# A change to a kernel

A Trainium2 kernel in raw Bass. Each change is traced through the code before it is run; then its result is given, and at the end why.

## The inputs

From the reference program:

~~~python
kernel_name = 'mk_prb_d1_jaxref_r8_bfec6f'
_drawn_inputs = setup_inputs
def setup_inputs(seed: int=0):
    np.random.seed(seed)
    _w = jnp.asarray
    def _L0_attn_setup():
        import jax, jax.numpy as jnp
        import numpy as np
        HEAD_NUM = 16
        NEG_BIG = 1000000.0
        key = jax.random.key(seed)
        ks = jax.random.split(key, 5)
        E = 128
        B, S = (1, 512)
        x = jax.random.normal(ks[0], (B, S, E), dtype=jnp.float32)
        W1 = jax.random.normal(ks[1], (E, 3 * E), dtype=jnp.float32) * (1.0 / np.sqrt(E))
        b1 = jax.random.normal(ks[2], (3 * E,), dtype=jnp.float32) * 0.02
        Wp = jax.random.normal(ks[3], (E, E), dtype=jnp.float32) * (1.0 / np.sqrt(E))
        bp = jax.random.normal(ks[4], (E,), dtype=jnp.float32) * 0.02
        return {'x': x, 'W1': W1, 'b1': b1, 'Wp': Wp, 'bp': bp}
    _L0_attn_in = _L0_attn_setup()
    def _L0_ffn_setup():
        import jax, jax.numpy as jnp
        import numpy as np
        TOP_K = 2
        def _ffn(x, gw, uw, dw):
            return jax.nn.silu(x @ gw.T) * (x @ uw.T) @ dw.T
        key = jax.random.key(seed)
        ks = jax.random.split(key, 8)
        w = lambda k, shape: jax.random.normal(k, shape, jnp.float32) * 0.02
        return dict(x=jax.random.normal(ks[0], (4, 256, 128), jnp.float32), gate_w=w(ks[1], (8, 128)), expert_gate=w(ks[2], (8, 352, 128)), expert_up=w(ks[3], (8, 352, 128)), expert_down=w(ks[4], (8, 128, 352)), shared_gate=w(ks[5], (352, 128)), shared_up=w(ks[6], (352, 128)), shared_down=w(ks[7], (128, 352)))
    _L0_ffn_in = _L0_ffn_setup()
    _d = {'L0_attn_x': _L0_attn_in['x'], 'L0_attn_W1': _L0_attn_in['W1'], 'L0_attn_b1': _L0_attn_in['b1'], 'L0_attn_Wp': _L0_attn_in['Wp'], 'L0_attn_bp': _L0_attn_in['bp'], 'L0_ffn_gate_w': _L0_ffn_in['gate_w'], 'L0_ffn_expert_gate': _L0_ffn_in['expert_gate'], 'L0_ffn_expert_up': _L0_ffn_in['expert_up'], 'L0_ffn_expert_down': _L0_ffn_in['expert_down'], 'L0_ffn_shared_gate': _L0_ffn_in['shared_gate'], 'L0_ffn_shared_up': _L0_ffn_in['shared_up'], 'L0_ffn_shared_down': _L0_ffn_in['shared_down']}
    _x0 = _d['L0_attn_x']
    _d['L0_attn_x'] = jax.random.normal(jax.random.fold_in(jax.random.key(seed), 1), (8, 512, 128), dtype=_x0.dtype)
    del _x0
    return _d
def setup_inputs(seed=0):
    import zlib
    import numpy as np
    out = dict(_drawn_inputs(seed))
    spreads = {}
    factors = {'L0_attn_b1': 17.328,
     'L0_attn_bp': 15.961,
     'L0_ffn_gate_w': 8.0,
     'L0_ffn_expert_gate': 8.0,
     'L0_ffn_expert_up': 8.0,
     'L0_ffn_expert_down': 8.0,
     'L0_ffn_shared_gate': 5.959,
     'L0_ffn_shared_up': 5.908,
     'L0_ffn_shared_down': 5.937}
    for name, (base, spread) in spreads.items():
        noise = np.random.default_rng([zlib.crc32(name.encode()), seed]).standard_normal(out[name].shape)
        drawn = base * np.exp(spread * noise) if base else spread * noise
        out[name] = jnp.asarray(drawn.astype(out[name].dtype))
    for name, factor in factors.items():
        out[name] = (out[name] * factor).astype(out[name].dtype)
    return out
~~~

## The kernel

This version passes the check below. Parts that the changes do not touch are left out, as marked.

~~~python
from contextlib import ExitStack
import concourse.bass as bass
from concourse import mybir
F32 = mybir.dt.float32
F32R = mybir.dt.float32r
BF16 = mybir.dt.bfloat16
I32 = mybir.dt.int32
U32 = mybir.dt.uint32
ALU = mybir.AluOpType
ACT = mybir.ActivationFunctionType
AX = mybir.AxisListType
P = 128
E = 128
B, S = 8, 512
T = B * S
H = 16
D = E // H
NB = S // P
NT = T // P
HG = 4
NG = H // HG
NX = 8
F = 352
FC = 3
# ... lines 25 to 30 stand in the diff
EPS = 1e-5
NEG = -1.0e30
NU = 11
ST_KB = [0, 0, 0, 0, 1, 1, 1, 1, 2, 2, 3]
ST_HEADS = [[0], [1], [2], [3], [0], [1], [2], [3], [0, 1], [2, 3], [0, 1, 2, 3]]
MX_QB = [0, 1, 1, 2, 2, 2, 2, 3, 3, 3, 3]
# ... lines 37 to 40 left out
PRIME_AO, PRIME_T, PRIME_F, PRIME_ATOUT, PRIME_A = 1, 2, 1, 1, 1
PRIME_HID, PRIME_HIDT, PRIME_Y = 1, 2, 3
def attention_moe_kernel(nc, x, w_qkv, b_qkv, w_out, b_out, gate_w, e_gu, e_down, s_gu, s_down, out):
    x_tok = x.rearrange("b s e -> (b s) e")
# ... lines 45 to 52 stand in the diff
            return stack.enter_context(nc.sbuf_tensor(name, shape, dt))
        def ps(name, shape, stack=ctx):
            return stack.enter_context(nc.psum_tensor(name, shape, F32))
        def sem(name):
            return ctx.enter_context(nc.semaphore(name))
        ident = sb("ident", [P, P])
        ident_bf = sb("ident_bf", [P, P], BF16)
        mask_qk = sb("mask_qk", [P, HG, P], BF16)
        before = sb("before", [P, P], BF16)
# ... lines 62 to 65 left out
        wqkv = sb("wqkv", [P, 3, E])
        bqkv = sb("bqkv", [P, 3])
        wout = sb("wout", [P, E])
        bout = sb("bout", [P, 1])
        gate = sb("gate", [P, NX])
# ... lines 71 to 77 stand in the diff
        lg = sb("lg", [P, NT, NX])
        bn = sb("bn", [P, NT, 6])
        mv = sb("mv", [P, NT, 2])
        var = sb("var", [P, NT])
# ... lines 82 to 87 stand in the diff
        def batch_buffers(i):
            q_bd[i] = sb(f"q_bd{i}", [P, H, S], F32R, attn)
            k_st[i] = sb(f"k_st{i}", [P, NG, S], F32R, attn)
            v32[i] = sb(f"v32_{i}", [P, NB, H, 32], F32, attn)
        batch_buffers(0)
        q_hi = sb("q_hi", [P, S], F32R, attn)
        q_lo = sb("q_lo", [P, S], F32R, attn)
        k_hi = sb("k_hi", [P, S], F32R, attn)
        k_lo = sb("k_lo", [P, S], F32R, attn)
        vT = sb("vT", [P, S], F32, attn)
# ... lines 98 to 104 left out
        two = sb("two", [P, NT, NX // 4], F32, attn)
# ... lines 106 to 117 left out
        a_tok = sb("a_tok", [P, NB, E], F32, attn)
        a_T = sb("a_T", [P, S], F32, attn)
        neg_max = sb("neg_max", [P, NG, HG, NB], F32, attn)
        m_row = [sb(f"m_row{g}", [HG * NB, P], F32R, attn) for g in range(NG)]
        one_row = sb("one_row", [1, S], F32, attn)
        inv_sum = sb("inv_sum", [P, NB * HG], F32, attn)
        first = ExitStack()
        x_all = sb("x_all", [P, NT, E], F32, first)
        first.close()
        probs = sb("probs", [P, NU, S], F32, attn)
        attn.close()
        ffn = ExitStack()
# ... lines 130 to 139 stand in the diff
        hidT = [sb(f"hidT{i}", [P, FC, 2, P], F32, ffn) for i in range(2)]
        y_sb = [sb(f"y_sb{i}", [P, 2, E], F32, ffn) for i in range(2)]
        xn_hi = sb("xn_hi", [P, T], F32R, ffn)
        xn_lo = sb("xn_lo", [P, T], F32R, ffn)
        sgu_hi = sb("sgu_hi", [P, 2, F], F32R, ffn)
        sgu_lo = sb("sgu_lo", [P, 2, F], F32R, ffn)
        s_sig = sb("s_sig", [P, FC, S], F32, ffn)
        s_hid = [sb(f"s_hid{i}", [P, FC, S], F32, ffn) for i in range(2)]
        a_in = [sb(f"a_in{i}", [P, S], F32, ffn) for i in range(2)]
        x_in = [sb(f"x_in{i}", [P, NB, E], F32, ffn) for i in range(2)]
        resT = sb("resT", [P, S], F32, ffn)
        picked = [sb(f"picked{i}", [P, 2, NB, E], F32, ffn) for i in range(2)]
        o_sb = [sb(f"o_sb{i}", [P, NB, E], F32, ffn) for i in range(2)]
        ffn.close()
        bank = [ps(f"bank{i}", [P, S]) for i in range(8)]
# ... lines 155 to 157 left out
        x_ld = [sem(f"x_ld{i}") for i in range(4)]
        ones_ld = [sem(f"ones_ld{i}") for i in range(2)]
        egu_ld = [sem(f"egu_ld{i}") for i in range(2)]
        edn_ld, egu_high, egu_split, xg_split, shared_high, shared_split = (
            sem(n) for n in ("edn_ld", "egu_high", "egu_split", "xg_split", "shared_high", "shared_split"))
        w_early, w_late = sem("w_early"), sem("w_late")
        consts, cleared, ones_set = sem("consts"), sem("cleared"), sem("ones_set")
        fill_done = sem("fill_done")
        stats, std_done = sem("stats"), sem("std_done")
        vec_p, stat1, o_half = sem("vec_p"), sem("stat1"), sem("o_half")
        xn_done, xT_done, xnT_done = sem("xn_done"), sem("xT_done"), sem("xnT_done")
        lg_done, lg_kept = sem("lg_done"), sem("lg_kept")
# ... lines 170 to 176 stand in the diff
        v_proj, v_biased, v_tr, v_ready = sem("v_proj"), sem("v_biased"), sem("v_tr"), sem("v_ready")
        mx_done, red_done, st_done, exp_done = ([sem(f"{n}{u}") for u in range(NU)] for n in ("mx_done", "red_done", "st_done", "exp_done"))
        masked, av_done = ([sem(f"{n}{kb}") for kb in range(NB)] for n in ("masked", "av_done"))
        m_tr, m_ready = sem("m_tr"), sem("m_ready")
        m_ld = [sem(f"m_ld{g}") for g in range(NG)]
        av_out, t_done = sem("av_out"), sem("t_done")
        inv_done, a_done, f_done, aT_ready, aT_st = (sem(n) for n in ("inv_done", "a_done", "f_done", "aT_ready", "aT_st"))
        xg_ld = [sem(f"xg_ld{i}") for i in range(2)]
        y_st = [sem(f"y_st{i}") for i in range(2)]
        xg_tr, xgT_done, gu_done, sg_done, hid_done, hid_tr, hidT_done, y_done, y_out = (
            sem(n) for n in ("xg_tr", "xgT_done", "gu_done", "sg_done", "hid_done", "hid_tr", "hidT_done", "y_done", "y_out"))
        sgu_done, ssig_done, shid_done, res_done, res_out, o_tr, o_base, o_sum = (
            sem(n) for n in ("sgu_done", "ssig_done", "shid_done", "res_done", "res_out", "o_tr", "o_base", "o_sum"))
        a_ld, r_ld = ([sem(f"{n}{i}") for i in range(2)] for n in ("a_ld", "r_ld"))
        got = [sem(f"got{i}") for i in range(2)]
        o_st = [sem(f"o_st{i}") for i in range(2)]
        block = ctx.enter_context(nc.Block())
        def half(b, par, n):
            if isinstance(b, int):
                return (b + n) // 2
            return b[1] + (par + n) // 2
        def at(b, par):
            return b if isinstance(b, int) else 2 * b[1] + par
        def shift(t, par, d):
            if isinstance(t, int):
                return t + d, (t + d) % 2
            return ("r", t[1] + (par + d) // 2), (par + d) % 2
# ... lines 204 to 208 left out
        def _(sp):
# ... lines 210 to 223 left out
            def split_rows_out(b, par):
                n = at(b, par)
                for c, (hi, lo, rows, done) in enumerate(((q_hi, q_lo, q_rows, q_wr), (k_hi, k_lo, k_rows, k_wr))):
                    sp.wait_ge(qk_split, sp.snap(2 * n + c + 1))
# ... lines 228 to 230 left out
            def split_rows_in(b, par):
                n = at(b, par)
                sp.wait_ge(q_wr, sp.snap(48 * (n + 1)))
                sp.wait_ge(k_wr, sp.snap(48 * (n + 1)))
                for j in range(HG):
                    strip = slice(32 * j, 32 * j + 3 * D)
                    sp.dma_start(q_bd[par][strip, j:H:HG, :].bitcast(F32), loads_of(q_rows)[j]).then_inc(qk_ld[par], 16)
                    sp.dma_start(k_st[par][strip, :, :].bitcast(F32), loads_of(k_rows)[j]).then_inc(qk_ld[par], 16)
            def max_row_in(b, par, g):
                n = at(b, par)
                sp.wait_ge(m_ready, sp.snap(NG * n + g + 1))
                sp.dma_start(q_bd[par][P - 1:P, HG * g:HG * (g + 1), :].bitcast(F32), m_row[g][:].bitcast(F32)).then_inc(m_ld[g], 16)
# ... lines 243 to 253 stand in the diff
            sp.wait_ge(fill_done, 32)
            split_rows_in(1, 1)
            constant_rows(1)
            for g in range(1, NG - 1):
                max_row_in(0, 0, g)
            sp.dma_start(wout[:], w_out).then_inc(w_late, 16)
            sp.dma_start(bout[:], b_out).then_inc(w_late, 16)
            sp.dma_start(sgu[:], s_gu).then_inc(w_late, 16)
            sp.dma_start(sdn[:, 0:2, :], s_down[0:2 * P, :].rearrange("(c f) e -> f c e", f=P)).then_inc(w_late, 16)
            sp.dma_start(sdn[0:FR, 2, :], s_down[2 * P:F, :]).then_inc(w_late, 16)
            def attention(b, par, more, more2):
                n = at(b, par)
                nxt, _ = shift(b, par, 1)
                nxt2, _ = shift(b, par, 2)
# ... lines 268 to 270 left out
                if more2:
                    sp.wait_ge(qk_ld[1 - par], sp.snap(16 * 2 * HG * (half(b, par, 1) + 1)))
# ... lines 273 to 275 left out
                if more2:
                    sp.wait_ge(st_done[NU - 1], sp.snap(NG * (n + 1)))
# ... lines 278 to 281 left out
                sp.wait_ge(aT_ready, sp.snap(n + 1 + PRIME_ATOUT))
                sp.dma_start(att_T.rearrange("b e s -> (b e) s")[bass.ds(dst, E), :], a_T[:]).then_inc(aT_st, 16)
# ... lines 284 to 286 left out
            attention(B - 2, 0, True, False)
            sp.wait_ge(st_done[NU - 1], NG * (B - 1))
# ... lines 289 to 293 left out
            sp.dma_start(edn[0:FR, :, 2, :], e_down[:, 2 * P:F, :].rearrange("x f e -> f x e")).then_inc(edn_ld, 16)
            def pair_rows(t, n):
                start = sp.snap(n * PR) if not isinstance(n, int) else n * PR
                return t[bass.ds(start, PR), :].rearrange("(k p) e -> p k e", p=P)
            sp.wait_ge(scattered, 16 * 2 * NT)
# ... lines 299 to 319 stand in the diff
                sp.dma_start(a_in[par][:], att_T.rearrange("b e s -> (b e) s")[bass.ds(src, E), :]).then_inc(a_ld[par], 16)
            def residual_in(b, par):
# ... lines 322 to 327 stand in the diff
                sp.wait_ge(o_sum, sp.snap(n + 1))
                sp.dma_start(out_tok[bass.ds(tok, S), :].rearrange("(n p) e -> p n e", p=P), o_sb[par][:]).then_inc(o_st[par], 16)
# ... lines 330 to 346 stand in the diff
            pool.wait_ge(vec_p, 1)
            pool.affine_select(out=ident[:], in_=ident[:], compare_op=ALU.not_equal, fill=1.0, base=0,
                               pattern=[[-1, P]], channel_multiplier=1).then_inc(consts, 1)
            pool.wait_ge(consts, 1)
            pool.tensor_copy(ident_bf[:], ident[:]).then_inc(consts, 1)
# ... lines 352 to 354 left out
            pool.memset(q_bd[0][:].bitcast(F32), 0.0).then_inc(cleared, 1)
# ... lines 356 to 363 left out
            pool.affine_select(out=mask_qk[:], in_=mask_qk[:], compare_op=ALU.is_ge, fill=NEG, base=0,
                               pattern=[[0, HG], [-1, P]], channel_multiplier=1)
            pool.affine_select(out=before[:], in_=before[:], compare_op=ALU.is_ge, fill=0.0, base=-1,
                               pattern=[[1, P]], channel_multiplier=-1)
            for i in range(2):
                pool.memset(v32[i][:, :, :, D:D + 1], 1.0)
            pool.iota(expert_no[:], pattern=[[1, NX]], base=0, channel_multiplier=0, allow_small_or_imprecise_dtypes=True)
            pool.iota(tile_start[:], pattern=[[P, NTILE]], base=0, channel_multiplier=0,
                      allow_small_or_imprecise_dtypes=True).then_inc(consts, 1)
            pool.memset(q_bd[1][:].bitcast(F32), 0.0).then_inc(cleared, 1)
            each = [P, NT, NX]
            chain = [0]
            def link(ins):
                chain[0] += 1
                ins.then_inc(vec_r, 1)
                pool.wait_ge(vec_r, chain[0])
# ... lines 380 to 383 left out
            def mask_block(n, g, kb):
                first = ([0] + AV_UNITS)[kb]
                for u in range(first, AV_UNITS[kb]):
                    pool.wait_ge(exp_done[u], n * NG + g + 1)
                heads = len(ST_HEADS[first])
                w = S - kb * P
                diag = probs[:, first:AV_UNITS[kb], 0:heads * w].rearrange("p u (h w) -> p u h w", h=heads)[:, :, :, 0:P]
                pool.affine_select(out=diag, in_=diag, compare_op=ALU.is_ge, fill=0.0, base=0,
                                   pattern=[[0, HG // heads], [0, heads], [1, P]], channel_multiplier=-1).then_inc(masked[kb], 1)
            for kb in range(NB):
                mask_block(0, 0, kb)
            pool.wait_ge(base_ready, 1)
            link(pool.tensor_tensor(slot[:], rank[:, 0:NT, :], base_row[:, None, :].broadcast_to(each), ALU.add))
            for c in range(2):
# ... lines 398 to 407 stand in the diff
                for k in range(NG):
                    g = (k + 1) % NG
                    n = b if g else b + 1
# ... lines 411 to 440 stand in the diff
                pe.matmul(proj_bank[:], wqkv[:, c, :], xnT[:, bass.ds(n * S, S)], start=True, stop=True).then_inc(done, 1)
            def v_transposes(n):
                pe.wait_ge(v_biased, n + 1)
                for k in range(NB):
                    ins = pe.transpose(proj_bank[:, k * P:(k + 1) * P], vT[:, k * P:(k + 1) * P], ident[:])
                ins.then_inc(v_tr, 1)
            def max_unit(par, g, u, dst):
                qb, heads = MX_QB[u], MX_HEADS[u]
                w = (qb + 1) * P
                for i, j in enumerate(heads):
                    pe.matmul(dst[:, i * w:(i + 1) * w], q_bd[par][0:P - 1, HG * g + j, qb * P:(qb + 1) * P],
# ... lines 452 to 455 left out
            def max_transposes(g, groups):
                pe.wait_ge(red_done[NU - 1], groups)
                pe.transpose(row_bank[0:HG * NB, 0:P], neg_max[:, g].rearrange("p h n -> p (h n)"), ident[:]).then_inc(m_tr, 1)
            def score_unit(par, g, u, dst):
                kb, heads = ST_KB[u], ST_HEADS[u]
# ... lines 461 to 465 left out
            def value_bundle(par, g, kb, groups):
                pe.wait_ge(masked[kb], groups)
                for j in range(HG):
                    u, lo = [(j, 0), (4 + j, 0), (8 + j // 2, j % 2 * 2 * P), (10, j * P)][kb]
# ... lines 470 to 472 left out
                ins.then_inc(av_done[kb], 1)
            def to_tokens(g):
                for k in range(NB):
                    ins = pe.transpose(row_bank[:, k * P:(k + 1) * P], av_sb[g % 2][:, k * P:(k + 1) * P], ident[:])
                ins.then_inc(t_done, 1)
            def to_features():
                for k in range(NB):
                    ins = pe.transpose(row_bank[:, k * P:(k + 1) * P], a_tok[:, k, :], ident[:])
                ins.then_inc(f_done, 1)
            def x_transposes(b):
                pe.wait_ge(xn_done, b + 1)
# ... lines 484 to 490 stand in the diff
                for n in range(b * NB, (b + 1) * NB):
                    ins = pe.matmul(lg_bank[:, n * NX:(n + 1) * NX], xnT[:, n * P:(n + 1) * P], gate[:],
                                    start=(n == 0), stop=True, skip_group_check=True)
# ... lines 494 to 499 left out
            lg_bank = bank[5]
# ... lines 501 to 572 left out
            g_bank, u_bank = bank[0:2], bank[2:4]
            xgT_bank, hidT_bank, y_bank = bank[4], bank[5:7], bank[7]
            def load_columns(step):
                clamped = "DVE clamps the expert before it multiplies"
                _, cols = nc.values_load_multi_w_load_instructions(
                    columns[0:1, bass.ds(step, 1), :].rearrange("o s c -> o (s c)"), engines=[mybir.EngineType.PE], min_val=0,
                    max_val=(NX - 1) * 2 * F, skip_runtime_bounds_check_because=clamped)
                return [c if k < 2 else nc.s_assert_within(c, 0, (NX - 1) * FC * E, skip_runtime_bounds_check_because=clamped)
                        for k, c in enumerate(cols)]
            def x_step(t, par):
# ... lines 583 to 589 stand in the diff
                hi, lo = (w[:].rearrange("p x a f -> p (x a f)") for w in (egu_hi, egu_lo))
                for k in range(2):
                    g, u = g_bank[k][:, 0:F], u_bank[k][:, 0:F]
                    gate_cols, up_cols = bass.ds(cols[k], F), bass.ds(cols[k] + F, F)
                    pe.matmul(g, xgT_hi[par][:, k, :], hi[:, gate_cols], start=True, stop=False)
                    pe.matmul(g, xgT_hi[par][:, k, :], lo[:, gate_cols], start=False, stop=False)
                    pe.matmul(u, xgT_hi[par][:, k, :], hi[:, up_cols], start=True, stop=False)
                    pe.matmul(u, xgT_hi[par][:, k, :], lo[:, up_cols], start=False, stop=False)
                    pe.matmul(g, xgT_lo[par][:, k, :], hi[:, gate_cols], start=False, stop=True)
                    pe.matmul(u, xgT_lo[par][:, k, :], hi[:, up_cols], start=False, stop=True).then_inc(gu_done, 1)
            def down(par, cols, step):
                pe.wait_ge(hidT_done, step)
                pe.wait_ge(y_out, step)
# ... lines 603 to 630 left out
            def attention(b, par, more, more2):
                n = at(b, par)
                for k in range(NG):
# ... lines 634 to 637 left out
                    for u in range(NU):
                        s = k * NU + u
                        if g or more:
# ... lines 641 to 644 left out
                            if not more:
                                if s == 0:
                                    pe.wait_ge(red_done[NU - 1], B * NG)
# ... lines 648 to 658 left out
                        if more:
                            if s == 0:
                                pe.wait_ge(qk_ld[1 - par], 16 * 2 * HG * (half(b, par, 1) + 1))
# ... lines 662 to 684 left out
                        if not more and k == NG - 1 and u == 0:
                            pe.wait_ge(columns_set, 2)
# ... lines 687 to 707 left out
            attention(B - 2, 0, True, False)
            attention(B - 1, 1, False, False)
            pe.wait_ge(aT_ready, B + PRIME_ATOUT)
            pe.wait_ge(edn_ld, 16 * FC)
            pe.wait_ge(w_late, 16 * 5)
            after_gate_up(0, 0, True, True, False)
            after_gate_up(1, 1, True, True, True)
            with pe.Fori(1, NPAIR // 2 - 1) as i:
                for par in range(2):
                    after_gate_up(("r", i), par, True, True, True)
            for t in range(NPAIR - 2, NPAIR + 1):
# ... lines 719 to 725 stand in the diff
                    m = min(P, F - c * P)
                    if not (isinstance(n, int) and n == 0):
                        pe.wait_ge(shid_done, FC * (n - 1) + c + 1)
                    tok = bass.ds(n * S, S)
                    for a in range(2):
                        dst, cols = bank[2 * c + a][0:m, :], slice(c * P, c * P + m)
                        pe.matmul(dst, sgu_hi[:, a, cols], xn_hi[:, tok], start=True, stop=False)
                        pe.matmul(dst, sgu_hi[:, a, cols], xn_lo[:, tok], start=False, stop=False)
                        ins = pe.matmul(dst, sgu_lo[:, a, cols], xn_hi[:, tok], start=False, stop=True)
                    ins.then_inc(sgu_done, 1)
            def shared_down(t, par):
                n = at(t, par)
                pe.wait_ge(a_ld[par], 16 * (half(t, par, 0) + 1))
# ... lines 739 to 741 left out
                for c in range(FC):
                    m = min(P, F - c * P)
                    pe.wait_ge(shid_done, FC * n + c + 1)
# ... lines 745 to 766 left out
        def _(act):
# ... lines 768 to 777 left out
            def xT_out(b):
                act.wait_ge(xT_done, b + 1)
                act.activation(xnT[:, b * S:(b + 1) * S], bank[b % 2][:], ACT.Copy).then_inc(xnT_done, 1)
# ... lines 781 to 794 left out
            act.wait_ge(lg_done, B)
            act.activation(lg[:].rearrange("p n x -> p (n x)"), bank[5][:, 0:NT * NX], ACT.Copy).then_inc(lg_kept, 1)
# ... lines 797 to 808 left out
            g_bank, xgT_bank, y_bank = bank[0:2], bank[4], bank[7]
            def x_out(t, par):
                n = at(t, par)
                act.wait_ge(xg_tr, n + 1)
                if not (isinstance(n, int) and n < 2):
                    act.wait_ge(gu_done, 2 * n - 2)
                act.activation(xgT_hi[par][:].rearrange("p k m -> p (k m)"), xgT_bank[:, 0:PR], ACT.Copy).then_inc(xgT_done, 1)
            def attention(b, par, more, more2):
                n = at(b, par)
                for k in range(NG):
                    g = (k + 1) % NG
                    finished, scored = held(act, n * NG + k + 1), held(act, n * NG + k + 2)
                    for u in range(NU):
# ... lines 822 to 825 left out
                        if u == 4:
                            for kb in range(NB):
                                act.wait_ge(av_done[kb], finished)
# ... lines 829 to 840 left out
            attention(B - 2, 0, True, False)
            attention(B - 1, 1, False, False)
            def sigmoid_part(t, par):
                n = at(t, par)
                for k in range(2):
                    act.wait_ge(gu_done, 2 * n + k + 1)
                    act.wait_ge(hid_done, n + PRIME_HID)
                    act.activation(sg[:, k, :], g_bank[k][:, 0:F], ACT.Silu).then_inc(sg_done, 1)
            def result(t, par):
# ... lines 850 to 856 stand in the diff
                    sigmoid_part(t, par)
                if has_next:
                    x_out(*shift(t, par, 1))
                if has_1:
                    result(*shift(t, par, -1))
            expert_step(0, 0, True, True, False)
            expert_step(1, 1, True, True, True)
            with act.Fori(1, NPAIR // 2 - 1) as i:
                for par in range(2):
                    expert_step(("r", i), par, True, True, True)
            for t in range(NPAIR - 2, NPAIR + 1):
                expert_step(t, t % 2, t < NPAIR, t + 1 < NPAIR, True)
            def shared_sigmoid(t, par):
                n = at(t, par)
                for c in range(FC):
                    m = min(P, F - c * P)
                    act.wait_ge(sgu_done, FC * n + c + 1)
                    if not (isinstance(n, int) and n == 0):
                        act.wait_ge(shid_done, FC * (n - 1) + c + 1)
                    act.activation(s_sig[0:m, c, :], bank[2 * c][0:m, :], ACT.Silu).then_inc(ssig_done, 1)
            def result_out(t, par):
# ... lines 878 to 881 left out
                act.activation(resT[:], bank[6][:], ACT.Identity, bias=bout[:, 0:1]).then_inc(res_out, 1)
# ... lines 883 to 891 left out
        def _(dve):
# ... lines 893 to 908 left out
            def variance(i):
                q = slice(i * QT, (i + 1) * QT)
                dve.wait_ge(stat1, i + 1)
                for n in range(i * QT, (i + 1) * QT):
                    ins = dve.bn_aggr(mv[:, n, :], bn[:, n, :])
                link(ins)
                dve.tensor_scalar(var[:, q], mv[:, q, 1], EPS, None, ALU.add).then_inc(stats, 1)
            def normal_rows(i):
                q = slice(i * QT, (i + 1) * QT)
                dve.wait_ge(std_done, i + 1)
                link(dve.reciprocal(rstd[:, q], std[:, q]))
                link(dve.scalar_tensor_tensor(out=newton[:, q], in0=rstd[:, q], scalar=-0.5, in1=rstd[:, q], op0=ALU.mult, op1=ALU.mult))
# ... lines 921 to 927 stand in the diff
                hi, lo, wr = ((q_hi, q_lo, q_wr), (k_hi, k_lo, k_wr))[c]
                dve.wait_ge(qk_hi, 2 * n + c + 1)
                if not (isinstance(n, int) and n == 0):
                    dve.wait_ge(wr, 48 * n)
                dve.scalar_tensor_tensor(out=lo[:], in0=proj_bank[:], scalar=bqkv[:, c:c + 1], in1=hi[:].bitcast(F32),
                                         op0=ALU.add, op1=ALU.subtract).then_inc(qk_split, 1)
            def value_bias(n):
                dve.wait_ge(v_proj, n + 1)
                if not (isinstance(n, int) and n == 0):
                    dve.wait_ge(v_tr, n)
                dve.tensor_scalar(vT[:], proj_bank[:], bqkv[:, 2:3], None, ALU.add).then_inc(v_biased, 1)
            def value_rows(n, par):
                dve.wait_ge(v_tr, n + 1)
                if not (isinstance(n, int) and n < 2):
                    dve.wait_ge(av_done[NB - 1], (n - 1) * NG)
# ... lines 943 to 962 left out
            dve.tensor_tensor(logit[:], lg[:], pick[:, :, None].broadcast_to(each), ALU.subtract).then_inc(z_ready, 1)
# ... lines 964 to 989 left out
            def max_rows(n, g):
# ... lines 991 to 993 left out
                dve.tensor_copy(m_row[g][:], row_bank[0:HG * NB, 0:P]).then_inc(m_ready, 1)
            def normalise(n, g):
# ... lines 996 to 999 left out
                if g == 0:
                    dve.wait_ge(f_done, n + PRIME_F)
                dve.tensor_tensor(a_tok[:, :, g * HG * D:(g + 1) * HG * D].rearrange("p n (h d) -> p n h d", d=D),
                                  row_bank[:].rearrange("p (n h c) -> p n h c", h=HG, c=32)[:, :, :, 0:D],
                                  inv_sum[:].rearrange("p (n h) -> p n h", h=HG)[:, :, :, None].broadcast_to([P, NB, HG, D]),
                                  ALU.mult).then_inc(a_done, 1)
# ... lines 1006 to 1023 left out
            link(dve.tensor_tensor_scan(end_row[:], ones_f[:], rows_f[:], 0.0, ALU.mult, ALU.add))
            dve.tensor_tensor(base_row[:], end_row[:], rows_f[:], ALU.subtract).then_inc(base_ready, 1)
# ... lines 1026 to 1029 left out
            dve.tensor_scalar(columns[:, 0:NPAIR, 0:2], pairs, float(NX - 1), float(2 * F), ALU.min, ALU.mult).then_inc(columns_set, 1)
            dve.tensor_scalar(columns[:, 2:NPAIR + 2, 2:4], pairs, float(NX - 1), float(FC * E), ALU.min, ALU.mult).then_inc(columns_set, 1)
            def x_low(t, par):
                n = at(t, par)
                dve.wait_ge(xgT_done, n + 1)
                dve.tensor_tensor(xgT_lo[par][:].rearrange("p k m -> p (k m)"), bank[4][:, 0:PR],
                                  xgT_hi[par][:].bitcast(F32).rearrange("p k m -> p (k m)"), ALU.subtract).then_inc(xg_split, 1)
            def split_weights(x):
                if x % (NX // 2) == 0:
                    dve.wait_ge(egu_ld[x // (NX // 2)], 16)
                dve.tensor_copy(egu_hi[:, x], egu_lo[:, x].bitcast(F32)).then_inc(egu_high, 1)
                dve.wait_ge(egu_high, x + 1)
                dve.tensor_tensor(egu_lo[:, x], egu_lo[:, x].bitcast(F32), egu_hi[:, x].bitcast(F32), ALU.subtract).then_inc(egu_split, 1)
            def attention(b, par, more, more2):
                n = at(b, par)
                for k in range(NG):
                    with_max = held(dve, (n + 1) * NG + k + 1)
                    for u in range(NU):
                        s = k * NU + u
                        if more:
                            reduce_unit(k, u, mx_bank[s % 2], with_max)
                        if u == 4 and k == 0:
                            max_rows(n, NG - 1)
                        if u == 4 and k and more:
                            max_rows(n + 1, k - 1)
                        if u == 0 and not more and k == NG - 1:
                            x_low(0, 0)
                        if u == 7:
                            normalise(n, k)
                        if u == 7 and not more and k in (1, 2):
                            for x in range(NX // 2 * (k - 1), NX // 2 * k):
                                split_weights(x)
                        if more and s == 5:
                            value_bias(n + 1)
# ... lines 1064 to 1069 left out
                        if u == 10 and k == NG - 1:
                            dve.wait_ge(f_done, n + 1 + PRIME_F)
                            dve.wait_ge(aT_st, 16 * (n + 1))
# ... lines 1073 to 1079 left out
            def hidden(t, par):
# ... lines 1081 to 1083 left out
                for k in range(2):
                    dve.wait_ge(sg_done, 2 * n + k + 1)
                    ins = dve.tensor_tensor(hid[:, k, :], sg[:, k, :], u_bank[k][:, 0:F], ALU.mult)
                ins.then_inc(hid_done, 1)
            def hiddenT_out(t, par):
                n = at(t, par)
                dve.wait_ge(hid_tr, n + 1)
                if not (isinstance(n, int) and n < 2):
                    dve.wait_ge(y_done, n - 1)
                dve.tensor_copy(hidT[par][:, 0:2].rearrange("p c k m -> p (c k m)"), hidT_bank[0][:])
                dve.tensor_copy(hidT[par][0:FR, 2].rearrange("p k m -> p (k m)"), hidT_bank[1][0:FR, 0:PR]).then_inc(hidT_done, 1)
            def expert_step(t, par, has_next):
                hidden(t, par)
                if has_next:
                    x_low(*shift(t, par, 1))
                hiddenT_out(t, par)
            for t in range(2):
                expert_step(t, t, True)
            with dve.Fori(1, NPAIR // 2 - 1) as i:
                for par in range(2):
                    expert_step(("r", i), par, True)
            for t in range(NPAIR - 2, NPAIR):
                expert_step(t, t % 2, t + 1 < NPAIR)
            def shared_hidden(t, par):
                n = at(t, par)
                for c in range(FC):
                    m = min(P, F - c * P)
                    dve.wait_ge(ssig_done, FC * n + c + 1)
                    if c == 0 and not (isinstance(n, int) and n < 2):
                        dve.wait_ge(res_done, n - 1)
                    dve.tensor_tensor(s_hid[par][0:m, c, :], s_sig[0:m, c, :], bank[2 * c + 1][0:m, :], ALU.mult).then_inc(shid_done, 1)
            def add_up(t, par):
                n = at(t, par)
                dve.wait_ge(o_tr, n + 1)
                dve.wait_ge(r_ld[par], 16 * (half(t, par, 0) + 1))
# ... lines 1119 to 1125 stand in the diff
                        o = o_sb[par][:, k, :]
                        ins = dve.scalar_tensor_tensor(out=o, in0=picked[par][:, c, k, :], scalar=topw[:, c, bass.ds(n * NB + k, 1)],
                                                       in1=o, op0=ALU.mult, op1=ALU.add)
                        if k == NB - 1:
# ... lines 1130 to 1132 left out
                            else:
                                ins.then_inc(o_sum, 1)
# ... lines 1135 to 1169 left out
~~~

## The check

Each version is built for the chip and then run in the instruction-level simulator with its race detector on. The run must end, and the outputs must be finite and agree with the reference within bounds. A version can fail by a data race, a semaphore race, a deadlock, NaN or inf, wrong values, a read of memory that it has not written, or a refusal by the build. The simulator fills memory that was never written with NaN and refuses most reads of bytes that still belong to an earlier tile. The race detector takes semaphore waits and drains, with what follows from them, as order. Queue order serves between TensorE's matmuls and transposes, except in the row-tile case below; on another engine it does not order a compute instruction's write after an earlier compute instruction's read, whatever the distance. It also counts as data races, when nothing orders them, two engines on one PSUM bank and 32-partition quadrant, reads included; two matmuls from different row tiles of one tiling mode into one bank and quadrant; and two Pool instructions in which different Q7 cores both read or both write the same 16 partitions, the cores being counted from each operand's start partition. A wait on an engine's compute instruction covers its earlier compute instructions. Most reads of SBUF or PSUM bytes last written under another tensor's name are refused, padding included.

## Change 1, to the kernel above

~~~diff
--- before.py
+++ after.py
@@ -25,6 +25,7 @@
 FR = F - 2 * P
 NTILE = 2 * T // P + NX
 SLOTS = NTILE * P
+ER = E + 1
 NPAIR = NTILE // 2
 PR = 2 * P
 SCALE = float(D) ** -0.5
@@ -45,8 +46,8 @@
     out_tok = out.rearrange("b s e -> (b s) e")
     q_rows = nc.dram_tensor("q_rows", [H, 3 * D, S], F32, kind="Internal").ap()
     k_rows = nc.dram_tensor("k_rows", [H, 3 * D, S], F32, kind="Internal").ap()
-    sorted_x = nc.dram_tensor("sorted_x", [SLOTS, E], F32, kind="Internal").ap()
-    sorted_y = nc.dram_tensor("sorted_y", [SLOTS, E], F32, kind="Internal").ap()
+    sorted_x = nc.dram_tensor("sorted_x", [SLOTS, ER], F32, kind="Internal").ap()
+    y_tok = nc.dram_tensor("y_tok", [1 + 2 * T, E], F32, kind="Internal").ap()
     att_T = nc.dram_tensor("att_T", [B, E, S], F32, kind="Internal").ap()
     with ExitStack() as ctx:
         def sb(name, shape, dt=F32, stack=ctx):
@@ -71,7 +72,7 @@
         sgu = sb("sgu", [P, 2, F])
         sdn = sb("sdn", [P, FC, E])
         xnT = sb("xnT", [P, T])
-        xn_rows = sb("xn_rows", [P, NT, E])
+        xn_rows = sb("xn_rows", [P, NT, ER])
         slot_idx = sb("slot_idx", [P, 2, NT], U32)
         topw = sb("topw", [P, 2, NT])
         columns = sb("columns", [1, NPAIR + 2, 4], I32)
@@ -82,6 +83,7 @@
         std = sb("std", [P, NT])
         rstd = sb("rstd", [P, NT])
         newton = sb("newton", [P, NT])
+        y_rows = sb("y_rows", [P, NPAIR, 2], U32)
         primed = sb("primed", [P, 9])
         attn = ExitStack()
         q_bd, k_st, v32 = [None, None], [None, None], [None, None]
@@ -130,10 +132,10 @@
         egu_lo = sb("egu_lo", [P, NX, 2, F], F32R, ffn)
         edn = sb("edn", [P, NX, FC, E], F32, ffn)
         egu_hi = sb("egu_hi", [P, NX, 2, F], F32R, ffn)
-        xg = [sb(f"xg{i}", [P, 2, E], F32, ffn) for i in range(2)]
+        xg = [sb(f"xg{i}", [P, 2, ER], F32, ffn) for i in range(2)]
         xgT_hi = [sb(f"xgT_hi{i}", [P, 2, P], F32R, ffn) for i in range(2)]
         xgT_lo = [sb(f"xgT_lo{i}", [P, 2, P], F32R, ffn) for i in range(2)]
-        used, free = NX * (4 * F + FC * E) + 4 * E + 8 * P, (H + NG) * S + NB * H * 32 + 5 * S + 5 * NT * NX
+        used, free = NX * (4 * F + FC * E) + 4 * ER + 8 * P, (H + NG) * S + NB * H * 32 + 5 * S + 5 * NT * NX
         sb("rest_before_odd_batches", [P, free - used], F32, ffn)
         sg = sb("sg", [P, 2, F], F32, ffn)
         hid = sb("hid", [P, 2, F], F32, ffn)
@@ -170,7 +172,8 @@
         vec = sem("vec")
         z_ready, e_ready, hot_ready, count_done, counts_kept, base_ready, routed = (
             sem(n) for n in ("z_ready", "e_ready", "hot_ready", "count_done", "counts_kept", "base_ready", "routed"))
-        scattered, columns_set, vec_r = sem("scattered"), sem("columns_set"), sem("vec_r")
+        scattered, columns_set, vec_r, rows_numbered, y_rows_kept = (
+            sem(n) for n in ("scattered", "columns_set", "vec_r", "rows_numbered", "y_rows_kept"))
         qk_proj, qk_hi, qk_split = sem("qk_proj"), sem("qk_hi"), sem("qk_split")
         q_wr, k_wr = sem("q_wr"), sem("k_wr")
         qk_ld = [sem(f"qk_ld{i}") for i in range(2)]
@@ -243,11 +246,12 @@
             split_rows_out(0, 0)
             sp.wait_ge(cleared, 2)
             split_rows_in(0, 0)
-            half_rows = SLOTS // P // 2 * E
+            half_rows = SLOTS // P * ER // 2
+            zeros = q_bd[1][:].bitcast(F32).rearrange("p h s -> p (h s)")
             sp.wait_ge(cleared, 3)
             for i in range(2):
                 sp.dma_start(sorted_x.rearrange("(p k) e -> p (k e)", p=P)[:, i * half_rows:(i + 1) * half_rows],
-                             q_bd[1][:, 0:half_rows // S, :].bitcast(F32).rearrange("p h s -> p (h s)")).then_inc(fill_done, 16)
+                             zeros[:, 0:half_rows]).then_inc(fill_done, 16)
             sp.wait_ge(qk_ld[0], 16 * 2 * HG)
             max_row_in(0, 0, 0)
             split_rows_out(1, 1)
@@ -299,21 +303,14 @@
             for t in range(2):
                 sp.dma_start(xg[t][:], pair_rows(sorted_x, t)).then_inc(xg_ld[t], 16)
             attention(B - 1, 1, False, False)
-            def expert_pair(t, par, load, store):
-                n = at(t, par)
-                if load:
-                    sp.wait_ge(xg_tr, sp.snap(n + 1))
-                    sp.dma_start(xg[par][:], pair_rows(sorted_x, n + 2)).then_inc(xg_ld[par], 16)
-                if store:
-                    sp.wait_ge(y_out, sp.snap(n - 1 + PRIME_Y))
-                    sp.dma_start(pair_rows(sorted_y, n - 2), y_sb[par][:]).then_inc(y_st[par], 16)
-            for t in range(2):
-                expert_pair(t, t, True, False)
-            with sp.Fori(1, NPAIR // 2 - 1) as i:
+            def expert_pair(t, par):
+                n = at(t, par)
+                sp.wait_ge(xg_tr, sp.snap(n + 1))
+                sp.wait_ge(y_rows_kept, sp.snap(n + 1))
+                sp.dma_start(xg[par][:], pair_rows(sorted_x, n + 2)).then_inc(xg_ld[par], 16)
+            with sp.Fori(0, NPAIR // 2 - 1) as i:
                 for par in range(2):
-                    expert_pair(("r", i), par, True, True)
-            for t in range(NPAIR - 2, NPAIR + 2):
-                expert_pair(t, t % 2, False, True)
+                    expert_pair(("r", i), par)
             def attention_in(b, par):
                 n = at(b, par)
                 src = n * E if isinstance(n, int) else sp.snap(n * E)
@@ -322,6 +319,12 @@
                 n = at(b, par)
                 tok = n * S if isinstance(n, int) else sp.snap(n * S)
                 sp.dma_start(x_in[par][:], x_tok[bass.ds(tok, S), :].rearrange("(n p) e -> p n e", p=P)).then_inc(r_ld[par], 16)
+            def results_in(b, par):
+                n = at(b, par)
+                for c in range(2):
+                    row = 1 + c * T + n * S
+                    row = row if isinstance(n, int) else sp.snap(row)
+                    sp.dma_start(picked[par][:, c], y_tok[bass.ds(row, S), :].rearrange("(n p) e -> p n e", p=P)).then_inc(got[par], 16)
             def last_out(b, par):
                 n = at(b, par)
                 tok = n * S if isinstance(n, int) else sp.snap(n * S)
@@ -330,17 +333,21 @@
             for b in range(2):
                 attention_in(b, b)
                 residual_in(b, b)
+            for par in range(2):
+                sp.wait_ge(y_st[par], 16 * NPAIR)
+            for b in range(2):
+                results_in(b, b)
             with sp.Fori(0, B // 2 - 1) as i:
                 for par in range(2):
                     sp.wait_ge(res_done, sp.snap(at(("r", i), par) + 1))
                     attention_in(("r", i + 1), par)
                     last_out(("r", i), par)
                     residual_in(("r", i + 1), par)
+                    results_in(("r", i + 1), par)
             for par in range(2):
                 last_out(B - 2 + par, par)
             for par in range(2):
                 sp.wait_ge(o_st[par], 16 * (B // 2))
-                sp.wait_ge(y_st[par], 16 * (NPAIR // 2))
         @block.gpsimd
         def _(pool):
             pool.memset(ident[:], 0.0).then_inc(vec_p, 1)
@@ -398,10 +405,17 @@
                 link(pool.tensor_tensor(hot[c][:], hot[c][:], slot[:], ALU.mult))
                 over_experts(slot_f[:, c, :], hot[c], ALU.add)
             pool.tensor_copy(slot_idx[:], slot_f[:]).then_inc(routed, 1)
-            def scatter(n):
-                for c in range(2):
-                    pool.indirect_dma_start(sorted_x, bass.IndirectOffsetOnAxis(ap=slot_idx[:, c, n:n + 1], axis=0),
-                                            xn_rows[:, n, :], None).then_inc(scattered, 16)
+            def number_rows(c):
+                pool.iota(xn_rows[:, :, E:ER].bitcast(U32), pattern=[[P, NT], [0, 1]], base=1 + c * T, channel_multiplier=1).then_inc(rows_numbered, 1)
+                pool.wait_ge(rows_numbered, c + 1)
+            def scatter(i):
+                c, n = divmod(i, NT)
+                if i == NT:
+                    pool.wait_ge(scattered, 16 * NT)
+                    number_rows(1)
+                pool.indirect_dma_start(sorted_x, bass.IndirectOffsetOnAxis(ap=slot_idx[:, c, n:n + 1], axis=0),
+                                        xn_rows[:, n, :], None).then_inc(scattered, 16)
+            number_rows(0)
             pool.wait_ge(routed, 1)
             pool.wait_ge(fill_done, 32)
             for b in range(B):
@@ -411,30 +425,34 @@
                     for kb in range(NB):
                         if n < B:
                             mask_block(n, g, kb)
-                        if b == 0 and kb in (1, 3):
-                            scatter(2 * k + kb // 2)
-                        if 0 < b < B - 1 and kb == 1:
-                            scatter((b + 1) * NB + k)
-            pool.wait_ge(f_done, B + PRIME_F)
-            pool.wait_ge(aT_st, 16 * (B + 1))
-            pool.wait_ge(w_late, 16 * 5)
-            split = ((xn_hi[:], xn_lo[:], xnT[:]), (sgu_hi[:], sgu_lo[:], sgu[:]))
-            for hi, _, whole in split:
-                pool.tensor_copy(hi, whole).then_inc(shared_high, 1)
-            pool.wait_ge(shared_high, 2)
-            for hi, lo, whole in split:
-                pool.tensor_tensor(lo, whole, hi.bitcast(F32), ALU.subtract).then_inc(shared_split, 1)
-            for par in range(2):
-                pool.wait_ge(y_st[par], 16 * (NPAIR // 2))
-            for b in range(B):
-                par = b % 2
-                if b >= 2:
-                    pool.wait_ge(o_sum, b - 1)
-                for n in range(NB):
-                    for c in range(2):
-                        pool.indirect_dma_start(picked[par][:, c, n, :], None, sorted_y,
-                                                bass.IndirectOffsetOnAxis(ap=slot_idx[:, c, b * NB + n:b * NB + n + 1], axis=0)
-                                                ).then_inc(got[par], 16)
+                        per = 4 if b == 0 else 2
+                        if b < B - 1 and kb % (NB // per) == NB // per - 1:
+                            scatter(2 * (b + (b > 0)) * NB + k * per + kb // (NB // per))
+            x_chunks = [(xn_hi[:, i * S:(i + 1) * S], xn_lo[:, i * S:(i + 1) * S], xnT[:, i * S:(i + 1) * S]) for i in range(B)]
+            splits = x_chunks + [(sgu_hi[:, a], sgu_lo[:, a], sgu[:, a]) for a in range(2)]
+            every = NPAIR // (len(splits) + 1)
+            def keep_rows(t):
+                pool.wait_ge(xg_ld[t % 2], 16 * (t // 2 + 1))
+                pool.tensor_copy(y_rows[:, t, :], xg[t % 2][:, :, E].bitcast(U32)).then_inc(y_rows_kept, 1)
+            for t in range(2):
+                keep_rows(t)
+            for t in range(NPAIR):
+                pool.wait_ge(y_rows_kept, t + 1)
+                pool.wait_ge(y_out, t + 1 + PRIME_Y)
+                for k in range(2):
+                    pool.indirect_dma_start(y_tok, bass.IndirectOffsetOnAxis(ap=y_rows[:, t, k:k + 1], axis=0),
+                                            y_sb[t % 2][:, k, :], None).then_inc(y_st[t % 2], 16)
+                if t + 2 < NPAIR:
+                    keep_rows(t + 2)
+                if t == 0:
+                    pool.wait_ge(f_done, B + PRIME_F)
+                    pool.wait_ge(aT_st, 16 * (B + 1))
+                    pool.wait_ge(w_late, 16 * 5)
+                if t % every == 0 and t // every < len(splits):
+                    hi, lo, whole = splits[t // every]
+                    pool.tensor_copy(hi, whole).then_inc(shared_high, 1)
+                    pool.wait_ge(shared_high, t // every + 1)
+                    pool.tensor_tensor(lo, whole, hi.bitcast(F32), ALU.subtract).then_inc(shared_split, 1)
         @block.tensor
         def _(pe):
             def project(n, c, done):
@@ -484,7 +502,7 @@
                 if b >= 2:
                     pe.wait_ge(xnT_done, b - 1)
                 for n in range(NB):
-                    ins = pe.transpose(bank[b % 2][:, n * P:(n + 1) * P], xn_rows[:, b * NB + n, :], ident[:])
+                    ins = pe.transpose(bank[b % 2][:, n * P:(n + 1) * P], xn_rows[:, b * NB + n, 0:E], ident[:])
                 ins.then_inc(xT_done, 1)
             def router(b):
                 pe.wait_ge(xnT_done, b + 1)
@@ -583,7 +601,7 @@
                 n = at(t, par)
                 pe.wait_ge(xg_ld[par], 16 * (half(t, par, 0) + 1))
                 for k in range(2):
-                    ins = pe.transpose(xgT_bank[:, k * P:(k + 1) * P], xg[par][:, k, :], ident[:])
+                    ins = pe.transpose(xgT_bank[:, k * P:(k + 1) * P], xg[par][:, k, 0:E], ident[:])
                 ins.then_inc(xg_tr, 1)
             def gate_up(par, cols, step):
                 pe.wait_ge(xg_split, step)
@@ -719,7 +737,7 @@
                 after_gate_up(t, t % 2, t + 1 < NPAIR, t < NPAIR, True)
             res_bank, tok_bank = bank[6], bank[7]
             pe.wait_ge(y_out, NPAIR + PRIME_Y)
-            pe.wait_ge(shared_split, 2)
+            pe.wait_ge(shared_split, B + 2)
             def shared_up(t, par):
                 n = at(t, par)
                 for c in range(FC):
@@ -850,7 +868,7 @@
                 n = at(t, par)
                 act.wait_ge(y_done, n + 1)
                 if not (isinstance(n, int) and n < 2):
-                    act.wait_ge(y_st[par], 16 * half(t, par, 0))
+                    act.wait_ge(y_st[par], 16 * 2 * half(t, par, 0))
                 act.activation(y_sb[par][:].rearrange("p k e -> p (k e)"), y_bank[:, 0:2 * E], ACT.Copy).then_inc(y_out, 1)
             def expert_step(t, par, has_t, has_next, has_1):
                 if has_t:
@@ -921,7 +939,7 @@
                 link(dve.tensor_tensor(newton[:, q], newton[:, q], var[:, q], ALU.mult))
                 link(dve.scalar_tensor_tensor(out=rstd[:, q], in0=newton[:, q], scalar=1.5, in1=rstd[:, q], op0=ALU.add, op1=ALU.mult))
                 for n in range(i * QT, (i + 1) * QT):
-                    ins = dve.tensor_scalar(xn_rows[:, n, :], x_all[:, n, :], mv[:, n, 0:1], rstd[:, n:n + 1], ALU.subtract, ALU.mult)
+                    ins = dve.tensor_scalar(xn_rows[:, n, 0:E], x_all[:, n, :], mv[:, n, 0:1], rstd[:, n:n + 1], ALU.subtract, ALU.mult)
                     if n % NB == NB - 1:
                         ins.then_inc(xn_done, 1)
             def split_low(n, c):
@@ -1119,7 +1137,7 @@
                 if not (isinstance(n, int) and n < 2):
                     dve.wait_ge(o_st[par], 16 * half(t, par, 0))
                 dve.tensor_tensor(o_sb[par][:], x_in[par][:], bank[7][:].rearrange("p (n e) -> p n e", e=E), ALU.add).then_inc(o_base, 1)
-                dve.wait_ge(got[par], 16 * 2 * NB * (half(t, par, 0) + 1))
+                dve.wait_ge(got[par], 16 * 2 * (half(t, par, 0) + 1))
                 dve.wait_ge(o_base, n + 1)
                 for c in range(2):
                     for k in range(NB):
~~~

### Trace

1. The diff, in order.
- `ER = E + 1` = 129.
- DRAM: `sorted_x` becomes [9216, 129]; `sorted_y` gives way to `y_tok` [8193, 128].
- SBUF: `xn_rows` [P,32,129], new `y_rows` [P,36,2] U32, `xg` [P,2,129], and `used` follows.
- Semaphores: `rows_numbered` and `y_rows_kept` are new.
- SP: zero fill of 4644 columns twice; `expert_pair` only loads; `results_in` loads `picked` by plain DMA; the `y_st` waits move.
- Pool: iota row numbers, 64 scatters through `scatter(i)`, then a loop over 36 pairs that scatters `y_sb`, copies row numbers and splits `xnT` and `sgu` in ten pieces. The gathers go.
- PE slices 0:E and waits `shared_split` at `B + 2`. ACT waits `16 * 2 * half`. DVE writes 0:E and waits `got` at `16 * 2 * (half + 1)`.

2. Fill. `SLOTS // P * ER // 2` = 72*129//2 = 4644, and two halves give 9288 = 72*129, the whole row. The source `zeros` has 16*512 = 8192 columns of `q_bd[1]`, cleared by Pool before `cleared` 3. `split_rows_in(1, 1)` still follows `fill_done` 32. Pool waits `fill_done` 32 before scattering. Closed.

3. Space and overlay. Permanent growth is 32*4 + 288 = 416 bytes; the total cannot be formed from the printed lines. `used` = 14336 + 516 + 1024 = 15876 and `free` = 10240 + 2048 + 2560 + 1280 = 16128, leaving 252 elements, positive. By the printed sizes `xg` lies from element 14336, over `vT`, and now reaches four elements (or a little alignment) into the next routing scratch. Could that still be live? The first load waits `scattered` at 1024, behind `routed`, which follows the routing; `vT` was the previous occupant's place already. Closed on the printed lines.

4. Row numbers. The iota gives 1 + c*4096 + 128n + p at [p, n], which is 1 + c*T + token. It writes only column 128. DVE's `xn_rows[:, n, 0:E]` writes precede `base_ready`, which Pool has waited on. `pool.wait_ge(rows_numbered, c + 1)` precedes the scatters. Does the second numbering overwrite a source in flight? At i = 32, `pool.wait_ge(scattered, 16 * NT)` = 512 is the full count of the 32 scatters issued, so all have landed. Closed.

5. Scatter count. For b=0, per = 4: i = 4k+kb, 0..15. For b=1: 16+2k+kb//2, 16..23. For b=3: 32..39. For b=6: 56..63. Total 64, and SP's `16 * 2 * NT` = 1024 matches. `divmod` gives c=0 for 0..31 and c=1 after.

6. Loads and `keep_rows`. The SP loop runs i=0..16, so t=0..33 loads pairs 2..35. Overwriting `xg[par]` needs both readers done: `xg_tr` n+1 for PE and `y_rows_kept` n+1 for Pool. Pool waits `xg_ld` at 16*(t//2+1), and the next load on that semaphore needs `y_rows_kept`, so the count is unambiguous. The copy is U32 to U32 with values up to 8192; even an fp32 path would be exact below 2^24. The column is whole, being scattered or zero filled. Closed.

7. Deadlock. Pool keeps 0 and 1 first, so loads 2 and 3 can go. Load 4 needs kept 3, which is after scatter 0, which needs `y_out` 4. ACT's step 1 runs sigmoid 1, `x_out(2)`, `result(0)`; it needs only pair 2. `x_out(4)` comes in step 3, after `result(1)`. The Pool waits at t=0 concern the end of attention and the weights, none of which depends on later pairs. No cycle is visible.

8. `y_sb` and `y_st`. Pair t adds 32 to `y_st[t % 2]`. ACT at t=2 waits 32, at t=20 waits 320, at t=35 waits 544: exactly the earlier pairs on that buffer. The next pair's scatters need `y_out`, after ACT's write, so no early completion can fill the count. Total 18*32 = 576 = `16 * NPAIR`. `y_rows` is waited through `y_rows_kept` t+1, already in Pool order.

9. Splits. len = 10, `every` = 36//11 = 3, t = 0,3,...,27; t=30 gives 10, excluded. `shared_high` waits 1..10, and `shared_split` ends at 10 = B+2. The eight chunks cover T. The waits on `f_done`, `aT_st` and `w_late` stand before the first one. Closed.

10. SP's tail now reaches `attention_in(0, 0)` before the last pairs finish. Is `att_T` landed, and is the memory under `a_in` and `x_in` free? The last `expert_pair` waits `y_rows_kept` 34, which is `keep_rows(33)`, in Pool order after `pool.wait_ge(aT_st, 16 * (B + 1))` at t=0 and after `y_out` 35. Closed by that wait.

11. `picked`. `results_in` reads rows 1 + c*T + n*S + 128k + p, matching step 4; all real rows are written, since every token has two slots. Both `y_st` waits at 576 come first. Two DMAs per batch give 32; DVE waits 32*(half+1). In the loop, `last_out` waits `o_sum` n+1 before the reload of `picked[par]`, so DVE is done reading. Closed.

12. Row 0 of `y_tok`. Padding slots hold zero, so they scatter to row 0. 9216 - 8192 = 1024 slots are padding. At pair t the `k = 0` and `k = 1` scatters go with no wait between, and pairs t and t+1 can overlap as well. The final tiles beyond the experts' padded rows hold only zeros, so two scatters in flight can both name row 0. Is the value used? `results_in` begins at row 1, so no output depends on it. The Trainium skill's DMA page, under its rules for kernel authors, says a repeated scatter index keeps one writer's data; that loses nothing here. It also says DMAs on one queue are unordered, so this is an unordered write-write pair in DRAM if the detector compares the rows actually named.

13. Can step 12 be settled? The earlier `sorted_x` scatters also overlap in time without waits but name distinct rows. Their passing excludes a conflict charged on the whole tensor, yet does not separate a detector that follows indices from one that leaves indirect writes of one queue alone. The printed lines do not decide it.

14. Weighing. Counts, buffer reuse, row mapping and load order close. The riskiest ordinary access is the reload of `xg`, closed by `sp.wait_ge(y_rows_kept, sp.snap(n + 1))`. The open danger is the dump row, harmless in value, which would be met as a data race on `y_tok`. The forecast is a pass by a modest margin, with B as the main alternative.

Verdict before the run: it passes the check (chance of passing: 60 in 100).

### Result

The version failed with a data race.

~~~text
RaceCondition: Single-core race (core 0)
WRITE(y_tok) without proper synchronization with prior op WRITE(y_tok) that updates y_st0 to 560, but this WRITE only waited on y_st0 >= 544. Both are SDMA packets (numbered per (queue, engine) ring, over the whole run, in the order their producers registered them): prior is packets on SWDGE queue 0 (qPoolDynamic) engines 0,1,2,3,4,5,6,7,8,9,10,11,12,13,14,15 (#132 on engine 0); current is packets on SWDGE queue 0 (qPoolDynamic) engines 0,1,2,3,4,5,6,7,8,9,10,11,12,13,14,15 (#133 on engine 0): the two DMAs spray these bytes over their engines differently (or the simulator does not know which e [cut]
Prior Instruction I-1713 :  PL DMACopy out=[dt.float32@y_tok_set:[[128, 8193], [1, 128]]] in=[dt.float32@y_sb0_set:[[256, 128], [1, 128]], dt.uint32@y_rows_set+68:[[72, 128], [1, 1]], R[Pool_last_index_1711]] queue=qPoolDynamic mode=Copy oob_is_err=True cce_op=AluOpType.bypass single_packet=False ant_dge_precooked=False  update:S[y_st0]+=16
Current Instruction I-1716 :  PL DMACopy out=[dt.float32@y_tok_set:[[128, 8193], [1, 128]]] in=[dt.float32@y_sb0_set+128:[[256, 128], [1, 128]], dt.uint32@y_rows_set+69:[[72, 128], [1, 1]], R[Pool_last_index_1714]] queue=qPoolDynamic mode=Copy oob_is_err=True cce_op=AluOpType.bypass single_packet=False ant_dge_precooked=False  update:S[y_st0]+=16
~~~

## Trying a fix

Step 12 found it: I-1713 and I-1716 are the `k = 0` and `k = 1` scatters of pair 34 (`y_rows` +68, +69), both naming row 0; the second waited only on 544, not 560. Adjacent pairs share the slip, so each scatter must wait for the one before.

~~~diff
--- before.py
+++ after.py
@@ -440,5 +440,9 @@
                 pool.wait_ge(y_rows_kept, t + 1)
                 pool.wait_ge(y_out, t + 1 + PRIME_Y)
+                if t:
+                    pool.wait_ge(y_st[1 - t % 2], 16 * 2 * ((t + 1) // 2))
                 for k in range(2):
+                    if k:
+                        pool.wait_ge(y_st[t % 2], 16 * (2 * (t // 2) + 1))
                     pool.indirect_dma_start(y_tok, bass.IndirectOffsetOnAxis(ap=y_rows[:, t, k:k + 1], axis=0),
                                             y_sb[t % 2][:, k, :], None).then_inc(y_st[t % 2], 16)
~~~

At t=34 the waits are 544 on `y_st[1]` and 560 on `y_st[0]`, each exactly what has been issued, so every scatter follows the last one's full completion. Later increments come after these waits, and no scatter's completion depends on a later Pool step, so no deadlock arises. Totals stay 576 and no space is added. The remaining risk is a fault in the tail, such as the reloads of `picked`, that the first stop hid. Chance of passing: 84 in 100.

The patched version passed the check.

The run confirms that ordering the scatters satisfies the check; it was not run on a chip. The patch cures the race. It gives up the overlap of a pair's two scatters and of neighbouring pairs, also where they share no row. The run does not prove the `y_st[1 - t % 2]` wait by itself, since both waits went in together. Repeated dump rows inside one scatter remain. No other printed place needs mending: the `sorted_x` scatters name distinct rows.

## Why change 1 failed

The deciding rule is that sharing a queue does not order a write after an earlier DMA's write; only waits and drains, with what follows from them, do. It comes from the check and from how a queue works. Before the change, SP stored `sorted_y` by slot, and every pair had rows of its own, so no dump row existed.

Only the checker objects. The Trainium skill's DMA page says a repeated index in one plain scatter keeps one writer's data and that a queue does not order the writes of separate DMAs; row 0 is never read, since `results_in` starts at 1, and real rows are unique.

The trace in hindsight. Steps 12 and 13 met the fault and left it open. Step 12 set beside it that no output depends on row 0, which is no defence under a check that fails unordered writes of the same bytes. Step 13 said "The printed lines do not decide it", and step 14 turned that into a pass. The check takes waits and drains as order and names no exemption for unread rows, so the weight belonged on a failure.

The collision could also be made certain by counting. With each expert padded to whole tiles, as step 12 takes it although the lines that pad are left out, the 8192 real rows fill at most 71 of 72 tiles, because eight experts waste fewer than 1024 slots in all. So the last tile is always empty, and the last pair collides: tile 70 is empty too, or the eight experts waste 896 slots, of which the last expert has at least 7, in tile 70. Adjacent pairs are open too, as step 12 said; the patched version orders them as well. The counts 544, 576 and 10 in steps 8 and 9 recount correctly.

To carry over. When padding entries of an indirect scatter are sent to a shared dump row, check that scatters which can be in flight together never name the same one, even if nobody reads it; give each in-flight scatter its own row or a wait.
